# A change to a kernel

A Trainium2 kernel in raw Bass. Each change is traced through the code before it is run; then its result is given, and at the end why.

## The inputs

From the reference program:

~~~python
kernel_name = 'mk_adaln_attn_ffn_d1_seqx_r8_c0a601'
~~~

The reference program's inputs, by name, type and shape:

~~~text
x: float32 [32, 32, 512]
itok_Bx16_0_63: int32 [32, 16]
itok_B_207_1644: int32 [32]
itok_B_8_3872: int32 [32]
L0_cond_Wq: float32 [4096, 512]
L0_cond_Wk: float32 [1024, 512]
L0_cond_Wv: float32 [1024, 512]
L0_cond_Wo: float32 [512, 4096]
L0_cond_q_norm_w: float32 [128]
L0_cond_k_norm_w: float32 [128]
L0_cond_k_cache: float32 [64, 32, 8, 128]
L0_cond_v_cache: float32 [64, 32, 8, 128]
L0_attn_w_qkv: float32 [1536, 512]
L0_attn_q_ln_w: float32 [512]
L0_attn_q_ln_b: float32 [512]
L0_attn_k_ln_w: float32 [512]
L0_attn_k_ln_b: float32 [512]
L0_attn_w_out: float32 [512, 512]
L0_cond2_log_dt: float32 [32]
L0_cond2_C: float32 [32, 64, 2]
L0_cond2_log_A_real: float32 [32, 64]
L0_cond2_A_imag: float32 [32, 64]
L0_cond2_D: float32 [32]
L0_ffn_W_base: float32 [512, 512]
L0_ffn_b_base: float32 [512]
L0_ffn_W_router: float32 [8, 512]
L0_ffn_b_router: float32 [8]
L0_ffn_lora_A: float32 [8, 512, 16]
L0_ffn_lora_B: float32 [8, 16, 512]
~~~

## The kernel

This version passes the check below. Parts that the changes do not touch are left out, as marked.

~~~python
import numpy as np
from contextlib import ExitStack
import concourse.bass as bass
# ... lines 4 to 9 stand in the diff
P = 128
B, S, DM = 32, 32, 512
TOK = B * S
TILES = TOK // P
BPT = P // S
KT = DM // P
HQ, HK, D = 32, 8, 128
REP = HQ // HK
PAGES, PSIZE, NPP = 64, 32, 16
L = NPP * PSIZE
LA = L + S
HALF = HK // 2
# ... lines 22 to 39 left out
LEAD = 16
PI_LOW = 3.1415925
C_ID = 0
C_KEY = C_ID + P
C_ALIBI = C_KEY + L
C_HM = C_ALIBI + NH2 * S
C_FREQ = C_HM + 8
C_LA = C_FREQ + D // 2
C_LB = C_LA + SA
C_REV = C_LB + SB2
C_S = C_REV + KT
# ... lines 51 to 53 left out
def constants():
# ... lines 55 to 60 left out
    bias = slopes[None, :, None].astype(np.float32) * rel[:, None, :].astype(np.float32)
# ... lines 62 to 72 left out
def link_on(eng, sem):
    at = {"from": 0, "base": 0, "n": 0}
    def link(ins):
        at["n"] += 1
        ins.then_inc(sem, 1)
        eng.wait_ge(sem, at["base"] + at["n"])
    def begin(i, each):
        at["from"], at["each"] = at["base"] + at["n"], each
        at["base"], at["n"] = i * each + at["from"], 0
    def end(count):
        assert at["n"] == at["each"], (at["n"], at["each"])
        at["base"], at["n"] = at["from"] + count * at["each"], 0
    link.begin, link.end, link.count = begin, end, lambda: at["base"] + at["n"]
    return link
def row_of(ap, n):
    return bass.AP(ap.tensor, 0, [[0, P], [1, n]])
class Plan:
    pass
def apart(eng, m):
    eng.sem_inc(m.passed, 1)
def build(nc, t):
    ctx = ExitStack()
    with ctx:
        m = Plan()
        ctx.enter_context(nc.allow_non_contiguous_dma(reason="single columns and vectors, a few KB in all"))
        m.sem = lambda name: ctx.enter_context(nc.semaphore(name))
        def scratch(name, shape):
            return nc.dram_tensor(name, shape, F32, kind="Internal").ap()
        def sbuf(name, shape, dt=F32):
            return ctx.enter_context(nc.sbuf_tensor(name, shape, dt))
        m.q_dram = scratch("q_dram", [B, D, HQ * S])
# ... lines 104 to 111 stand in the diff
        m.keys = sbuf("keys", [P, L])[:, :]
        m.small = sbuf("small", [P, 256])
        m.idx = sbuf("idx", [P, 2, B, KT], I32)
        m.idx_now = sbuf("idx_now", [P, 2, KT], I32)
        m.pages = sbuf("pages", [1, B * NPP], I32)
        m.psum = ctx.enter_context(nc.psum_tensor("psum", [P, 8 * 512], F32))
        m.passed = m.sem("passed")
        m.lens = m.small[:, 0:B]
# ... lines 120 to 125 stand in the diff
        convolve(nc, t, m)
        feed_forward(nc, t, m)
def bank(m, i, w=512):
    return m.psum[:, i * 512:i * 512 + w]
def turns_off(nc, link, turn_count, angle, quarter, dst, add):
    link(nc.vector.tensor_scalar(turn_count, angle, 1.0 / TWO_PI, quarter, ALU.mult, ALU.add))
    link(nc.vector.tensor_scalar(turn_count, turn_count, MAGIC, MAGIC, ALU.add, ALU.subtract))
    link(nc.vector.scalar_tensor_tensor(dst, turn_count, -PI_A, angle, ALU.mult, ALU.add))
    link(nc.vector.scalar_tensor_tensor(dst, turn_count, -PI_B, dst, ALU.mult, ALU.add))
# ... lines 135 to 163 stand in the diff
    cfreq = wk[:, 1536:1536 + H2]
    csid = wk[:, 1600:1601]
    eps_rms = wk[:, 1602:1603]
    ssq, rms, rinv = (wk[:, 1616 + 16 * i:1632 + 16 * i] for i in range(3))
    pages_b = wk[:, 2048:2048 + B * NPP].bitcast(I32)
    lens_i = wk[:, 2560:2560 + B].bitcast(I32)
    pos_i = wk[:, 2600:2600 + TILES].bitcast(I32)
# ... lines 171 to 287 stand in the diff
                link(nc.vector.tensor_scalar(m.idx[rows, 0, :, :], by_quarter[rows, :, :, r], float(PSIZE), csid[rows, :],
                                             ALU.mult, ALU.add))
            nc.vector.tensor_scalar(m.idx[:, 1, :, :], m.idx[:, 0, :, :], float(PAGES * PSIZE), None, ALU.add)
            link(nc.vector.tensor_tensor(ang[0].rearrange("p (t d) -> p t d", t=TILES),
                                         poscol.unsqueeze(2).broadcast_to([P, TILES, H2]),
# ... lines 293 to 298 stand in the diff
                for lo in range(2):
                    own = normw[:, w, lo * H2:(lo + 1) * H2].unsqueeze(1).broadcast_to([P, TILES, H2])
                    other = normw[:, w, (1 - lo) * H2:(2 - lo) * H2].unsqueeze(1).broadcast_to([P, TILES, H2])
                    nc.vector.tensor_tensor(rope_t[:, 2 * w, :, lo * H2:(lo + 1) * H2], cos, own, ALU.mult)
# ... lines 303 to 354 stand in the diff
    kg = m.kv[:, 0:2 * KW].rearrange("p (s g h k) -> p s g h k", s=2, g=NPP + 1, h=HALF)
    vg = m.kv[:, 2 * KW:].rearrange("p (s t h d) -> p s t h d", s=2, t=KT + 1, h=HALF)
    q_t = m.qb[:, :].rearrange("p (s h n) -> p s h n", s=2, h=HK)
    tiles = m.wk[:, 0:8 * LA].rearrange("p (s n) -> p s n", s=8)
    mask, masked, probs = tiles[:, 0:2], tiles[:, 2:4], tiles[:, 4:8]
    probs_t = m.wk[:, 8 * LA:].rearrange("p (s n) -> p s n", s=2)
    out_t = m.big[:, :].rearrange("p (h n) -> p h n", h=HQ)
    row_max, bias, row_sum, inv_sum = (m.small[:, 128 + 4 * i:132 + 4 * i] for i in range(4))
    UNITS = B * HK
    PER = 16
    ITERS = UNITS // PER
# ... lines 366 to 383 left out
    with nc.Block() as block:
        @block.sync
        def _(sp):
            regs = [sp.alloc_register(f"page{i}") for i in range(NPP)]
            with sp.Fori(0, ITERS) as it:
                for jh in range(4):
                    hb = 4 * it + jh
                    n = 2 * it + jh // 2
                    slot, half = jh % 2, jh % 2
                    if half == 0:
                        sp.wait_ge(scored, n * HK - HK + LEAD)
                        sp.dma_start(q_t[:, (jh // 2) % 2, :, :].rearrange("p h n -> p (h n)"),
                                     m.q_dram[bass.ds(n, 1), :, :].rearrange("o p n -> p (o n)")).then_inc(q_in[(jh // 2) % 2], 16)
                    sp.wait_ge(scored, hb * HALF - HALF + LEAD)
                    sp.dma_start(kg[:, slot, NPP, :, :].rearrange("p h k -> p (h k)"),
                                 m.k_dram[half, bass.ds(n, 1), :, :].rearrange("o p n -> p (o n)")).then_inc(k_in[slot], 16)
# ... lines 400 to 402 left out
                    for g, page in enumerate(batch_pages):
                        sp.dma_start(kg[:, slot, g, :, :].rearrange("p h k -> p (h k)"),
                                     t["kT"][half, bass.ds(page, 1), :, :].rearrange("o p n -> p (o n)")).then_inc(k_in[slot], 16)
        @block.gpsimd
        def _(pool):
            v_rows = t["v"].rearrange("a g k n -> (a g k) n")
            def gather(hb, n, half):
                slot = half
                pool.wait_ge(summed, hb * HALF - HALF + LEAD)
                nc.gpsimd.tensor_copy(m.idx_now[:, slot, :], m.idx[:, half, bass.ds(n, 1), :].rearrange("p o k -> p (o k)")).then_inc(rows_ready, 1)
                pool.wait_ge(rows_ready, hb + 1)
                apart(pool, m)
                for k in range(KT):
                    pool.indirect_dma_start(out=vg[:, slot, k, :, :].rearrange("p h d -> p (h d)"), out_offset=None, in_=v_rows,
                                            in_offset=bass.IndirectOffsetOnAxis(ap=m.idx_now[:, slot, k:k + 1], axis=0)).then_inc(v_in[slot], 16)
                pool.dma_start(vg[0:S, slot, KT, :, :].rearrange("p h d -> p (h d)"),
                               m.v_dram[half, bass.ds(n * S, S), :]).then_inc(v_in[slot], 16)
# ... lines 420 to 423 left out
        def _(pe):
            for s in (scored, p_turned, summed):
                pe.sem_inc(s, LEAD)
            def scores(it, j):
                u, slot, h = PER * it + j, (j // HALF) % 2, j % HALF
                if j % HK == 0:
                    pe.wait_ge(q_in[(j // HK) % 2], 16 * it + 16)
                if j % HALF == 0:
                    pe.wait_ge(k_in[slot], (2 * it + j // HK) * K_DMAS + K_DMAS)
# ... lines 433 to 435 left out
                nc.tensor.matmul(scores_bank(j)[:, L:LA], lhs, kg[:, slot, NPP, h, :], start=True, stop=True).then_inc(scored, 1)
            def turn(u, j):
                pe.wait_ge(normed, u + 1 + LEAD)
                pe.wait_ge(p_copied, u + LEAD)
                for k in range(KT):
                    nc.tensor.transpose(bank(m, 4)[:, k * P:(k + 1) * P], probs[:, j % 4, k * P:(k + 1) * P], m.ident)
                nc.tensor.transpose(bank(m, 5)[0:S, 0:P], probs[:, j % 4, L:LA], m.ident).then_inc(p_turned, 1)
            def output(it, u, j):
                slot, h = (j // HALF) % 2, j % HALF
                if j % HALF == 0:
                    pe.wait_ge(v_in[slot], (2 * it + j // HK) * V_DMAS + V_DMAS)
# ... lines 447 to 453 left out
            def iteration(it, first):
                for j in range(PER):
                    scores(it, j)
                    if not (first and j < 2):
                        turn(PER * it + j - 2, (j - 2) % PER)
                    if not (first and j < 3):
                        output(it if j >= 3 else it - 1, PER * it + j - 3, (j - 3) % PER)
# ... lines 461 to 469 left out
        def _(dve):
            for s in (maxed, biased, inverted, normed):
                dve.sem_inc(s, LEAD)
            link = link_on(dve, vector_order)
            link(nc.vector.memset(mask[:, :, L:LA], 0.0))
            def normalise(u, j):
                dve.wait_ge(exped, u + 1 + LEAD)
                nc.vector.reciprocal(inv_sum[:, j % 4:j % 4 + 1], row_sum[:, j % 4:j % 4 + 1]).then_inc(inverted, 1)
# ... lines 478 to 480 left out
            def iteration(it, first):
                link.begin(0 if first else it - 1, 2)
                for j in range(PER):
# ... lines 484 to 490 left out
                    nc.vector.tensor_tensor_reduce(out=masked[:, j % 2, :], in0=scores_bank(j), in1=mask[:, j // HK, :], scale=1.0,
                                                   scalar=-3.0e38, op0=ALU.add, op1=ALU.max,
                                                   accum_out=row_max[:, j % 4:j % 4 + 1]).then_inc(maxed, 1)
                    dve.wait_ge(maxed, u + 1 + LEAD)
                    nc.vector.tensor_scalar(bias[:, j % 4:j % 4 + 1], row_max[:, j % 4:j % 4 + 1], -SCALE, None, ALU.mult).then_inc(biased, 1)
# ... lines 496 to 503 left out
        def _(act):
            for s in (exped, p_copied, stored):
                act.sem_inc(s, LEAD)
            def exponentials(u, j):
                act.wait_ge(biased, u + 1 + LEAD)
                act.wait_ge(p_turned, u + 1 - 4 + LEAD)
                nc.scalar.activation(probs[:, j % 4, :], masked[:, j % 2, :], ACT.Exp, bias=bias[:, j % 4:j % 4 + 1], scale=SCALE,
                                     accum_out=row_sum[:, j % 4:j % 4 + 1]).then_inc(exped, 1)
            def copy_turned(u, j):
# ... lines 513 to 515 left out
                nc.scalar.activation(probs_t[0:S, j % 2, L:L + P], bank(m, 5)[0:S, 0:P], ACT.Copy).then_inc(p_copied, 1)
            def store(n, u, j):
                act.wait_ge(summed, u + 1 + LEAD)
                h = j % HK
                nc.scalar.activation(out_t[:, h * REP:(h + 1) * REP, bass.ds(n * S, S)],
                                     bank(m, 6 + j % 2)[:, 0:P].rearrange("p (g s) -> p g s", g=REP), ACT.Copy).then_inc(stored, 1)
            def iteration(it, first):
                for j in range(PER):
                    u = PER * it + j
                    exponentials(u, j)
                    if not (first and j < 2):
                        copy_turned(u - 2, (j - 2) % PER)
                    if not (first and j < 4):
                        store(2 * it + (j - 4) // HK, u - 4, (j - 4) % PER)
# ... lines 530 to 538 left out
def project_out(nc, t, m):
    sem = m.sem
    RING = 4
# ... lines 542 to 564 left out
    with nc.Block() as block:
        @block.sync
        def _(sp):
            with sp.Fori(0, HQ // RING) as it:
                for i in range(RING):
                    sp.wait_ge(head_done, RING * it + i + 1 - RING + LEAD)
                    sp.dma_start(wo[:, i, :], t["wo"][bass.ds(RING * it + i, 1), :, :].rearrange("o p n -> p (o n)")).then_inc(wo_in[i], 16)
            sp.dma_start(m.w_qkv, t["w_qkv"]).then_inc(w_qkv_in, 16)
            sp.wait_ge(w_qkv_in, 16)
        @block.gpsimd
        def _(pool):
            pool.dma_start(log_dt, row_of(t["log_dt"], S)).then_inc(ssm_in, 16)
            for dst, name in ((log_a, "log_a"), (a_im, "a_imag"), (c_re, "c_re"), (c_im, "c_im")):
                pool.dma_start(dst, t[name]).then_inc(ssm_in, 16)
            pool.dma_start(tab[:, 0:SA + SB2], t["consts"][:, C_LA:C_LB + SB2]).then_inc(ssm_in, 16)
            pool.dma_start(quarter, t["consts"][:, C_QTR:C_QTR + 1]).then_inc(ssm_in, 16)
            pool.wait_ge(ssm_in, 16 * 7)
        @block.tensor
        def _(pe):
            pe.sem_inc(head_done, LEAD)
            def heads(it, first, last):
                for i in range(RING):
                    pe.wait_ge(wo_in[i], 16 * it + 16)
                    for n in range(KT):
                        for h in range(HT):
                            rhs = out_t[:, bass.ds(RING * it + i, 1), h * 512:(h + 1) * 512].rearrange("p o n -> p (o n)")
                            ins = nc.tensor.matmul(bank(m, n * HT + h), wo[:, i, n * P:(n + 1) * P], rhs,
                                                   start=first and i == 0, stop=last and i == RING - 1)
                    ins.then_inc(head_done, 1)
            heads(0, True, False)
            with pe.Fori(1, HQ // RING - 1) as it:
                heads(it, False, False)
            heads(HQ // RING - 1, False, True)
        @block.vector
        def _(dve):
# ... lines 600 to 683 left out
        def _(act):
# ... lines 685 to 703 left out
def attend_own(nc, t, m):
    sem = m.sem
    o = KT * TOK
    region = {}
    for name, cols in (("alibi", NH2 * S), ("x", TILES * DM), ("ct", DM), ("qkv", 3 * DM), ("norm", 2 * DM), ("qT", DM), ("kT", DM),
                       ("keys", 4 * 8 * P), ("vals", 4 * 8 * 64), ("soft", NH2 * S), ("pexp", NH2 * S), ("pT", NH2 * S), ("aT", DM),
                       ("w_out", KT * DM), ("um", DM), ("umT", KT * TOK)):
        region[name] = m.big[:, o:o + cols]
# ... lines 712 to 727 left out
    def cols(n):
# ... lines 729 to 762 left out
    with nc.Block() as block:
        @block.sync
        def _(sp):
            sp.dma_start(region["alibi"], t["consts"][:, C_ALIBI:C_ALIBI + NH2 * S]).then_inc(parts_in, 16)
            sp.dma_start(head_mask, t["consts"][:, C_HM:C_HM + 8]).then_inc(parts_in, 16)
            sp.dma_start(ln.rearrange("p w k -> p (w k)"), t["ln"].rearrange("p w k -> p (w k)")).then_inc(parts_in, 16)
            sp.dma_start(skip, row_of(t["d_skip"], S)).then_inc(parts_in, 16)
            sp.dma_start(last_row, t["consts"][:, C_LAST:C_LAST + 1]).then_inc(parts_in, 16)
            sp.dma_start(w_out, t["w_out"]).then_inc(parts_in, 16)
            sp.dma_start(m.x, t["x"].rearrange("(t p) n -> p t n", p=P)).then_inc(parts_in, 16)
            sp.wait_ge(lag_made, 1)
            sp.dma_start(m.lag_dram[:, 0:L].rearrange("s (a b) -> a s b", a=SA), lags[0:SA, :].rearrange("p (s b) -> p s b", s=S)).then_inc(lag_out, 16)
            sp.dma_start(m.lag_dram[:, L:L + P], zero[0:S, :]).then_inc(lag_out, 16)
            sp.wait_ge(lag_out, 32)
        @block.gpsimd
        def _(pool):
# ... lines 779 to 798 left out
        def _(pe):
# ... lines 800 to 806 left out
            def project(tile):
                pe.wait_ge(tile_in, tile + 1 + LEAD)
                for c in range(3):
                    pe.wait_ge(clipped, 3 * tile + c + 1 - 3 + LEAD)
                    for k in range(KT):
                        ins = nc.tensor.matmul(bank(m, QKV + c), ct[:, k, :], m.w_qkv[:, k, c * DM:(c + 1) * DM],
                                               start=(k == 0), stop=(k == KT - 1))
                    ins.then_inc(made, 1)
# ... lines 815 to 861 left out
        def _(act):
# ... lines 863 to 870 left out
            def values(tile):
                act.wait_ge(clipped, 3 * tile + 3 + LEAD)
                act.wait_ge(attended, tile + LEAD)
                for b in range(BPT):
                    for h in range(4):
                        src = qkv[b * S:(b + 1) * S, 2, :].rearrange("p (g h d) -> p g h d", g=8, h=4)[:, :, h, :]
                        ins = nc.scalar.activation(val_blocks[h * S:(h + 1) * S, b, :, h, :], src, ACT.Copy)
                ins.then_inc(vals_ready, 1)
            def tile_steps(tile, last):
                act.wait_ge(qk_turned, tile + 1 + LEAD)
                act.wait_ge(scored, tile + LEAD)
                for k in range(KT):
                    ins = nc.scalar.activation(q_t[:, k, :], bank(m, TR)[:, k * P:(k + 1) * P], ACT.Identity,
                                               scale=ln[:, 0, k:k + 1], bias=ln[:, 1, k:k + 1])
# ... lines 885 to 900 left out
        def _(dve):
# ... lines 902 to 978 left out
def convolve(nc, t, m):
    sem = m.sem
    RING = 4
# ... lines 982 to 997 left out
    with nc.Block() as block:
        @block.sync
        def _(sp):
            sp.dma_start(rev, t["consts"][:, C_REV:C_REV + KT]).then_inc(rev_in, 16)
            with sp.Fori(0, S // RING) as it:
                for i in range(RING):
                    sp.wait_ge(convolved, RING * it + i + 1 - RING + LEAD)
                    src = bass.AP(m.lag_dram.tensor, (RING * it + i) * (L + P), [[1, P], [1, L]])
                    sp.dma_start(toep[:, i, :], src).then_inc(toep_in[i], 16)
# ... lines 1007 to 1009 left out
            sp.dma_start(m.b_base, row_of(t["b_base"], DM)).then_inc(ffn_in, 16)
            sp.dma_start(m.b_router, row_of(t["b_router"], EXP)).then_inc(ffn_in, 16)
            sp.wait_ge(ffn_in, 16 * 5)
        @block.tensor
        def _(pe):
            pe.sem_inc(convolved, LEAD)
            with pe.Fori(0, S // RING) as it:
                for i in range(RING):
                    s = RING * it + i
                    pe.wait_ge(toep_in[i], 16 * it + 16)
                    pe.wait_ge(copied, s + 1 - RING + LEAD)
                    for d in range(KT):
                        ins = nc.tensor.matmul(bank(m, i)[:, d * B:KT * B], toep[:, i, L - (d + 1) * P:L - d * P],
                                               u_t[:, 0:KT - d, :, bass.ds(s, 1)].rearrange("p k b o -> p k (b o)"),
                                               start=(d == 0), stop=(d == KT - 1), skip_group_check=True)
                    ins.then_inc(convolved, 1)
        @block.vector
        def _(dve):
            dve.sem_inc(copied, LEAD)
            link = link_on(dve, order)
            dve.wait_ge(rev_in, 16)
            link(nc.vector.tensor_tensor(mask, rev.unsqueeze(2).broadcast_to([P, KT, B]), m.lens2.unsqueeze(1).broadcast_to([P, KT, B]), ALU.is_lt))
            with dve.Fori(0, S // RING) as it:
                for i in range(RING):
                    s = RING * it + i
                    dve.wait_ge(convolved, s + 1 + LEAD)
                    nc.vector.tensor_tensor(y_t[:, :, :, bass.ds(s, 1)].rearrange("p k b o -> p k (b o)"),
                                            bank(m, i)[:, 0:KT * B].rearrange("p (k b) -> p k b", k=KT), mask, ALU.mult).then_inc(copied, 1)
            dve.wait_ge(copied, S + LEAD)
def feed_forward(nc, t, m):
    sem = m.sem
    o = 0
    def cols(n, slots=2):
# ... lines 1043 to 1057 left out
    with nc.Block() as block:
        @block.scalar
        def _(act):
            for s in (tile_ready, l_copied):
                act.sem_inc(s, LEAD)
            def fetch(tile, j):
                act.wait_ge(based, tile + 1 - 2 + LEAD)
                nc.scalar.activation(y_tile[:, j, :].rearrange("p (k n) -> p k n", k=KT), m.y_t[:, :, bass.ds(tile * P, P)], ACT.Copy).then_inc(tile_ready, 1)
            def lora(tile, j):
                act.wait_ge(l_turned, tile + 1 + LEAD)
                act.wait_ge(summed, tile + 1 - 2 + LEAD)
                nc.scalar.activation(lora_t[:, j, :], bank(m, 6 + j)[:, 0:P], ACT.Copy).then_inc(l_copied, 1)
            def iteration(it, last):
                fetch(2 * it + 1, 1)
                lora(2 * it, 0)
                lora(2 * it + 1, 1)
                if not last:
                    fetch(2 * it + 2, 0)
# ... lines 1076 to 1080 left out
        def _(pe):
            for s in (routed, based, l_turned, summed):
                pe.sem_inc(s, LEAD)
            with pe.Fori(0, TILES // 2) as it:
                for j in range(2):
# ... lines 1086 to 1096 left out
                    nc.tensor.transpose(bank(m, 6 + j)[:, 0:P], lora_w[:, j, :], m.ident).then_inc(l_turned, 1)
# ... lines 1098 to 1100 left out
        def _(dve):
            for s in (weighted, finished):
                dve.sem_inc(s, LEAD)
            tt, ts = nc.vector.tensor_tensor, nc.vector.tensor_scalar
            link = link_on(dve, order)
            with dve.Fori(0, TILES // 2) as it:
                link.begin(it, 2 * 9)
                for j in range(2):
# ... lines 1109 to 1123 left out
                    tt(lora_w[:, j, :].rearrange("p (e r) -> p e r", e=EXP), bank(m, 4 + j)[:, EXP:RL].rearrange("p (e r) -> p e r", e=EXP),
                       w.unsqueeze(2).broadcast_to([P, EXP, RANK]), ALU.mult).then_inc(weighted, 1)
# ... lines 1126 to 1129 left out
                    tt(result[:, j, :], rest[:, j, :], bank(m, 2 * j), ALU.add).then_inc(finished, 1)
            link.end(TILES // 2)
        @block.sync
        def _(sp):
            for s in out_done:
                sp.sem_inc(s, 16)
            with sp.Fori(0, TILES // 2) as it:
                for j in range(2):
                    sp.wait_ge(finished, 2 * it + j + 1 + LEAD)
                    sp.dma_start(t["out"][bass.ds((2 * it + j) * P, P), :], result[:, j, :]).then_inc(out_done[j], 16)
            for s in out_done:
                sp.wait_ge(s, 16 * (TILES // 2) + 16)
def layouts(i):
    def kt(w):
        return w.reshape(w.shape[0], KT, P).transpose(2, 1, 0)
    x = i["x"].reshape(TOK, DM)
    back = i["L0_ffn_W_base"][:, :].reshape(DM, KT, P)[:, :, ::-1].transpose(2, 1, 0)
    router = i["L0_ffn_W_router"].reshape(EXP, KT, P)[:, :, ::-1].transpose(2, 1, 0)
    lora = i["L0_ffn_lora_A"].transpose(0, 2, 1).reshape(ER, KT, P)[:, :, ::-1].transpose(2, 1, 0)
    twice = lambda a: np.concatenate([a, a], 0)
    return {
# ... lines 1151 to 1157 stand in the diff
        "wo": i["L0_cond_Wo"].reshape(DM, HQ, D).transpose(1, 2, 0),
        "w_qkv": kt(i["L0_attn_w_qkv"]), "w_out": kt(i["L0_attn_w_out"]),
        "ln": np.stack([i["L0_attn_" + n].reshape(KT, P).T for n in ("q_ln_w", "q_ln_b", "k_ln_w", "k_ln_b")], 1),
        "log_dt": i["L0_cond2_log_dt"], "log_a": twice(i["L0_cond2_log_A_real"].T), "a_imag": twice(i["L0_cond2_A_imag"].T),
        "c_re": twice(i["L0_cond2_C"][:, :, 0].T), "c_im": twice(i["L0_cond2_C"][:, :, 1].T), "d_skip": i["L0_cond2_D"],
        "w_base": back, "b_base": i["L0_ffn_b_base"], "w_rl": np.concatenate([router, lora], 2),
        "b_router": i["L0_ffn_b_router"], "lora_b": i["L0_ffn_lora_B"].reshape(ER, DM),
# ... lines 1165 to 1176 left out
~~~

## The check

Each version is built for the chip and then run in the instruction-level simulator with its race detector on. The run must end, and the outputs must be finite and agree with the reference within bounds. A version can fail by a data race, a semaphore race, a deadlock, NaN or inf, wrong values, a read of memory that it has not written, or a refusal by the build. The simulator fills memory that was never written with NaN and refuses most reads of bytes that still belong to an earlier tile.

## Change 1, to the kernel above

~~~diff
--- before.py
+++ after.py
@@ -4,6 +4,7 @@
 from concourse import mybir
 F32 = mybir.dt.float32
 I32 = mybir.dt.int32
+F32R = mybir.dt.float32r
 ALU = mybir.AluOpType
 ACT = mybir.ActivationFunctionType
 AX = mybir.AxisListType
@@ -104,8 +105,6 @@
         m.k_dram = scratch("k_dram", [2, B, D, HALF * S])
         m.v_dram = scratch("v_dram", [2, TOK, HALF * D])
         m.lag_dram = scratch("lag_dram", [S, L + P])
-        m.big = sbuf("big", [P, HQ * TOK])
-        m.kv = sbuf("kv", [P, 2 * (NPP + 1) * HALF * S + 2 * (KT + 1) * HALF * D])
         m.qb = sbuf("qb", [P, 2 * HQ * S])
         m.wk = sbuf("wk", [P, 8 * LA + 2 * 5 * P])
         m.ident = sbuf("ident", [P, P])[:, :]
@@ -120,6 +119,8 @@
         m.lens2_rows = m.small[:, 40:40 + TILES]
         m.lens2 = m.small[:, 96:96 + B]
         project_all(nc, t, m)
+        m.big = sbuf("big", [P, HQ * TOK])
+        m.kv = sbuf("kv", [P, 2 * (NPP + 1) * HALF * S + 2 * (KT + 1) * HALF * D])
         attend_pages(nc, t, m)
         project_out(nc, t, m)
         attend_own(nc, t, m)
@@ -135,29 +136,32 @@
     link(nc.vector.scalar_tensor_tensor(dst, turn_count, -PI_C, dst, ALU.mult, ALU.add))
     link(nc.vector.tensor_scalar(dst, dst, add, PI_LOW, ALU.add, ALU.min))
     return nc.vector.tensor_scalar(dst, dst, -PI_LOW, None, ALU.max)
+def exact(ap):
+    return ap.bitcast(F32R)
 def project_all(nc, t, m):
     sem = m.sem
     CQ = HQ * D // 512
     CK = HK * D // 512
     CH = CQ + 2 * CK
-    ROPE = CQ + CK
-    RING = 5
-    USES = ROPE // RING
+    PAIR = 2 * TILES
+    VU = CK * TILES
+    UNITS = (CQ + CK) * TILES
+    ITERS = CQ // 2
+    LAG = 3
+    RING = 4
     H2 = D // 2
-    big, kv, qb, wk = m.big, m.kv, m.qb, m.wk
-    o = KT * CH * 512
-    w1 = big[:, 0:o].rearrange("p (k n) -> p k n", k=KT)
-    x_tile = big[:, o:o + 2 * DM].rearrange("p (s k n) -> p s k n", s=2, k=KT)
-    o += 2 * DM
-    rope_t = big[:, o:o + 4 * TILES * D].rearrange("p (w t d) -> p w t d", w=4, t=TILES)
-    o += 4 * TILES * D
-    raw = big[:, o:o + RING * 512].rearrange("p (s n) -> p s n", s=RING)
-    roped = kv[:, 0:5 * 512].rearrange("p (s n) -> p s n", s=RING)
-    stage_q = kv[:, 5 * 512:10 * 512].rearrange("p (s n) -> p s n", s=RING)
-    stage_v = kv[:, 10 * 512:12 * 512].rearrange("p (s n) -> p s n", s=2)
-    prod_s = kv[:, 12 * 512:14 * 512].rearrange("p (s n) -> p s n", s=2)
-    junk = kv[:, 14 * 512:15 * 512]
     AW = TILES * H2
+    qb, wk = m.qb, m.wk
+    scope = ExitStack()
+    def region(name, shape):
+        return scope.enter_context(nc.sbuf_tensor(name, [P] + shape, F32))
+    x_high, x_low = region("x_high", [TILES, DM]), region("x_low", [TILES, DM])
+    w_high, w_low = region("w1_high", [2, KT * 512]), region("w1_low", [2, KT * 512])
+    w_raw, x_raw = region("w1_raw", [2, KT * 512]), region("x_raw", [TILES, DM])
+    rope_t = region("rope_tables", [4, TILES, D])
+    raw, roped = region("raw", [RING, 512]), region("roped", [RING, 512])
+    stage_q, stage_v = region("stage_q", [RING, 512]), region("stage_v", [RING, 512])
+    prod_s, junk = region("prod_s", [2, 512]), region("junk", [512])
     ang = [qb[:, i * AW:(i + 1) * AW] for i in range(4)]
     cs = wk[:, 0:2 * AW].rearrange("p (w n) -> p w n", w=2)
     normw = wk[:, 2 * AW:2 * AW + 2 * D].rearrange("p (w d) -> p w d", w=2)
@@ -171,117 +175,182 @@
     len2_i = wk[:, 2608:2608 + TILES].bitcast(I32)
     len2b_i = wk[:, 2616:2616 + B].bitcast(I32)
     poscol = wk[:, 2660:2660 + TILES]
-    tables_in, w_in = sem("tables_in"), sem("w_in")
-    x_in = [sem("x_in0"), sem("x_in1")]
+    tables_in = sem("tables_in")
+    x_in = [sem(f"x_in{i}") for i in range(TILES)]
+    w_in = [sem("w_in0"), sem("w_in1")]
+    x_high_ready, x_low_ready = sem("x_high_ready"), sem("x_low_ready")
+    w_high_ready, w_low_ready = sem("w_high_ready"), sem("w_low_ready")
     vector_order, scalar_order = sem("vector_order1"), sem("scalar_order1")
     angles_ready, trig_ready = sem("angles_ready"), sem("trig_ready")
     projected = sem("projected")
+    released = sem("released")
     norms_ready = sem("norms_ready")
-    released = sem("released")
     rotated = sem("rotated")
+    scaled = sem("scaled")
     turned = sem("turned")
     staged = sem("staged")
     q_out = [sem(f"q_out{i}") for i in range(RING)]
-    v_out = [sem(f"v_out{i}") for i in range(CK)]
+    v_out = [sem(f"v_out{i}") for i in range(RING)]
     TABLES = 16 * (8 + 2 * BPT + 2)
-    with nc.Block() as block:
-        @block.gpsimd
-        def _(pool):
-            with pool.Fori(0, TILES // 2) as it:
-                for j in range(2):
-                    pool.wait_ge(projected, CH * (2 * it + j) + LEAD - CH)
-                    pool.dma_start(x_tile[:, j, :, :].rearrange("p k n -> p (k n)"),
-                                   t["xT"][bass.ds(2 * it + j, 1), :, :].rearrange("o p n -> p (o n)")).then_inc(x_in[j], 16)
+    def chunk_of(it, i):
+        return CK + 2 * it + i // TILES
+    with scope, nc.Block() as block:
         @block.sync
         def _(sp):
             for i in range(RING):
                 sp.sem_inc(q_out[i], 16)
-            for i in range(CK):
                 sp.sem_inc(v_out[i], 16)
-            sp.dma_start(m.ident, t["consts"][:, C_ID:C_ID + P]).then_inc(tables_in, 16)
-            sp.dma_start(m.keys, t["consts"][:, C_KEY:C_KEY + L]).then_inc(tables_in, 16)
-            sp.dma_start(cfreq, t["consts"][:, C_FREQ:C_FREQ + H2]).then_inc(tables_in, 16)
-            sp.dma_start(csid, t["consts"][:, C_S:C_S + 1]).then_inc(tables_in, 16)
-            for w, name in enumerate(("q_norm", "k_norm")):
-                sp.dma_start(normw[:, w, :], row_of(t[name], D)).then_inc(tables_in, 16)
-            sp.dma_start(lens_i, row_of(t["lens"], B)).then_inc(tables_in, 16)
-            sp.dma_start(len2b_i, row_of(t["lens2"], B)).then_inc(tables_in, 16)
+            def load_weights(c, slot):
+                sp.dma_start(w_raw[:, slot, :], t["w1"][bass.ds(c, 1), :, :].rearrange("o p n -> p (o n)")).then_inc(w_in[slot], 16)
+            def load_x(tile):
+                sp.dma_start(x_raw[:, tile, :], t["xT"][tile, :, :]).then_inc(x_in[tile], 16)
+            load_x(0)
+            load_weights(0, 0)
+            for tile in range(1, TILES):
+                load_x(tile)
+            load_weights(1, 1)
+            for u in range(VU):
+                if u % TILES == 1:
+                    c = u // TILES + 2
+                    sp.wait_ge(w_low_ready, KT * (c - 1))
+                    load_weights(c, c % 2)
+                sp.wait_ge(released, u + 1 + LEAD)
+                sp.dma_start(m.v_dram[u // TILES, (u % TILES) * P:(u % TILES + 1) * P, :], stage_v[:, u % RING, :]).then_inc(v_out[u % RING], 16)
+            def iteration(it, keys):
+                for i in range(PAIR):
+                    tile, c = i % TILES, 2 * it + i // TILES
+                    if tile == 1 and not keys:
+                        sp.wait_ge(w_low_ready, KT * (c + CK + 1))
+                        load_weights(c + CK + 2, (CK + i // TILES) % 2)
+                    sp.wait_ge(staged, PAIR * it + i + 1 + LEAD)
+                    src = stage_q[:, i % RING, :].rearrange("p (b n) -> p b n", b=BPT)
+                    rows = slice(tile * BPT, (tile + 1) * BPT)
+                    dst = m.k_dram[i // TILES, rows, :, :] if keys else m.q_dram[rows, :, bass.ds(c * P, P)]
+                    sp.dma_start(dst.rearrange("b p n -> p b n"), src).then_inc(q_out[i % RING], 16)
+            with sp.Fori(0, ITERS) as it:
+                iteration(it, False)
+            iteration(ITERS, True)
+            for i in range(RING):
+                sp.wait_ge(q_out[i], 16 + 16 * UNITS // RING)
+                sp.wait_ge(v_out[i], 16 + 16 * VU // RING)
+        @block.gpsimd
+        def _(pool):
+            pool.sem_inc(scaled, LEAD)
+            pool.dma_start(m.ident, t["consts"][:, C_ID:C_ID + P]).then_inc(tables_in, 16)
             for b in range(BPT):
                 for dst, name in ((pos_i, "lens"), (len2_i, "lens2")):
-                    sp.dma_start(dst[b * S:(b + 1) * S, :],
-                                 bass.AP(t[name].tensor, b, [[0, S], [BPT, TILES]])).then_inc(tables_in, 16)
-            sp.dma_start(pages_b, row_of(t["table"], B * NPP)).then_inc(tables_in, 16)
-            sp.dma_start(m.pages[:, :], bass.AP(t["table"].tensor, 0, [[0, 1], [1, B * NPP]])).then_inc(tables_in, 16)
-            for k in range(KT):
-                sp.dma_start(w1[:, k, :], t["w1"][:, k, :]).then_inc(w_in, 16)
-            with sp.Fori(0, TILES // 2) as it:
-                for j in range(2):
-                    b0 = (2 * it + j) * BPT
-                    for c in range(CH):
-                        if c < ROPE:
-                            sp.wait_ge(staged, (2 * it + j) * ROPE + c + 1 + LEAD)
-                            src = stage_q[:, c % RING, :].rearrange("p (b n) -> p b n", b=BPT)
-                            if c < CQ:
-                                dst = m.q_dram[bass.ds(b0, BPT), :, c * P:(c + 1) * P]
-                            else:
-                                dst = m.k_dram[c - CQ, bass.ds(b0, BPT), :, :]
-                            sp.dma_start(dst.rearrange("b p n -> p b n"), src).then_inc(q_out[c % RING], 16)
-                        else:
-                            sp.wait_ge(released, (2 * it + j) * CH + c + 1 + LEAD)
-                            sp.dma_start(m.v_dram[c - ROPE, bass.ds((2 * it + j) * P, P), :],
-                                         stage_v[:, c - ROPE, :]).then_inc(v_out[c - ROPE], 16)
-            for i in range(RING):
-                sp.wait_ge(q_out[i], 16 + 16 * USES * TILES)
-            for i in range(CK):
-                sp.wait_ge(v_out[i], 16 + 16 * TILES)
+                    pool.dma_start(dst[b * S:(b + 1) * S, :],
+                                   bass.AP(t[name].tensor, b, [[0, S], [BPT, TILES]])).then_inc(tables_in, 16)
+            pool.dma_start(csid, t["consts"][:, C_S:C_S + 1]).then_inc(tables_in, 16)
+            pool.dma_start(cfreq, t["consts"][:, C_FREQ:C_FREQ + H2]).then_inc(tables_in, 16)
+            for w, name in enumerate(("q_norm", "k_norm")):
+                pool.dma_start(normw[:, w, :], row_of(t[name], D)).then_inc(tables_in, 16)
+            pool.dma_start(lens_i, row_of(t["lens"], B)).then_inc(tables_in, 16)
+            pool.dma_start(len2b_i, row_of(t["lens2"], B)).then_inc(tables_in, 16)
+            pool.dma_start(pages_b, row_of(t["table"], B * NPP)).then_inc(tables_in, 16)
+            pool.dma_start(m.keys, t["consts"][:, C_KEY:C_KEY + L]).then_inc(tables_in, 16)
+            pool.dma_start(m.pages[:, :], bass.AP(t["table"].tensor, 0, [[0, 1], [1, B * NPP]])).then_inc(tables_in, 16)
+            with pool.Fori(0, ITERS + 1) as it:
+                for i in range(PAIR):
+                    pool.wait_ge(rotated, PAIR * it + i + 1 + LEAD)
+                    pool.wait_ge(turned, PAIR * it + i + 1 - RING + LEAD)
+                    apart(pool, m)
+                    g = i % RING
+                    for h in range(4):
+                        ins = nc.gpsimd.tensor_scalar(roped[:, g, h * P:(h + 1) * P], raw[:, g, h * P:(h + 1) * P],
+                                                      rinv[:, 4 * g + h:4 * g + h + 1], 1.0, ALU.mult, ALU.mult)
+                    ins.then_inc(scaled, 1)
         @block.scalar
         def _(act):
-            act.sem_inc(norms_ready, LEAD)
-            act.sem_inc(staged, LEAD)
-            act.sem_inc(released, LEAD)
-            act.wait_ge(angles_ready, 1)
-            nc.scalar.activation(cs[:, 0, :], ang[1], ACT.Sin).then_inc(trig_ready, 1)
-            act.wait_ge(angles_ready, 2)
-            nc.scalar.activation(cs[:, 1, :], ang[2], ACT.Sin).then_inc(trig_ready, 1)
+            for s in (released, norms_ready, staged):
+                act.sem_inc(s, LEAD)
+            def split_x(tile):
+                act.wait_ge(x_in[tile], 16)
+                nc.scalar.activation(exact(x_high[:, tile, :]), x_raw[:, tile, :], ACT.Copy).then_inc(x_high_ready, 1)
+            def split_weights(uses, slot, k):
+                act.wait_ge(w_in[slot], 16 * uses)
+                cols = slice(k * 512, (k + 1) * 512)
+                nc.scalar.activation(exact(w_high[:, slot, cols]), w_raw[:, slot, cols], ACT.Copy).then_inc(w_high_ready, 1)
+            split_x(0)
+            for k in range(KT):
+                split_weights(1, 0, k)
+            for tile in range(1, TILES // 2):
+                split_x(tile)
+            for u in range(VU):
+                act.wait_ge(projected, u + 1 + LEAD)
+                act.wait_ge(v_out[u % RING], 16 * (u // RING) + 16)
+                nc.scalar.activation(stage_v[:, u % RING, :], bank(m, u % RING), ACT.Copy).then_inc(released, 1)
+                if u < TILES // 2:
+                    split_x(u + TILES // 2)
+                c, tile = u // TILES, u % TILES
+                if tile % 2 == 1:
+                    split_weights((c + 1) // 2 + 1, (c + 1) % 2, tile // 2)
+                if u == VU // 2 + 2:
+                    act.wait_ge(angles_ready, 1)
+                    nc.scalar.activation(cs[:, 0, :], ang[1], ACT.Sin).then_inc(trig_ready, 1)
+                    act.wait_ge(angles_ready, 2)
+                    nc.scalar.activation(cs[:, 1, :], ang[2], ACT.Sin).then_inc(trig_ready, 1)
             link = link_on(act, scalar_order)
-            with act.Fori(0, TILES // 2) as it:
-                link.begin(it, 2 * ROPE)
-                for j in range(2):
-                    for c in range(CH):
-                        u, r = (2 * it + j) * CH + c, (2 * it + j) * ROPE + c
-                        act.wait_ge(projected, u + 1 + LEAD)
-                        if c >= ROPE:
-                            act.wait_ge(v_out[c - ROPE], (2 * it + j) * 16 + 16)
-                            nc.scalar.activation(stage_v[:, c - ROPE, :], bank(m, c % 3), ACT.Copy).then_inc(released, 1)
-                        else:
-                            act.wait_ge(rotated, r + 1 - RING + LEAD)
-                            nc.scalar.activation(raw[:, c % RING, :], bank(m, c % 3), ACT.Copy).then_inc(released, 1)
-                            act.wait_ge(released, u + 1 + LEAD)
-                            g = c % 4
-                            for h in range(4):
-                                ins = nc.scalar.activation(junk[:, h * P:(h + 1) * P], raw[:, c % RING, h * P:(h + 1) * P],
-                                                           ACT.Square, accum_out=ssq[:, 4 * g + h:4 * g + h + 1])
-                            link(ins)
-                            nc.scalar.activation(rms[:, 4 * g:4 * g + 4], ssq[:, 4 * g:4 * g + 4], ACT.Sqrt,
-                                                 scale=1.0 / D, bias=eps_rms).then_inc(norms_ready, 1)
-                        if c >= 2:
-                            e = c - 2
-                            act.wait_ge(turned, (2 * it + j) * ROPE + e + 1 + LEAD)
-                            act.wait_ge(q_out[e % RING], ((2 * it + j) * USES + e // RING) * 16 + 16)
-                            nc.scalar.activation(
-                                stage_q[:, e % RING, :].rearrange("p (b h s) -> p h b s", b=BPT, h=4),
-                                bank(m, 3 + e % 2).rearrange("p (h b s) -> p h b s", h=4, b=BPT), ACT.Copy).then_inc(staged, 1)
-                link.end(TILES // 2)
+            def release(it, i, last):
+                r, g = PAIR * it + i, i % RING
+                act.wait_ge(projected, VU + r + 1 + LEAD)
+                act.wait_ge(scaled, r + 1 - RING + LEAD)
+                nc.scalar.activation(raw[:, g, :], bank(m, g), ACT.Copy).then_inc(released, 1)
+                act.wait_ge(released, VU + r + 1 + LEAD)
+                for h in range(4):
+                    ins = nc.scalar.activation(junk[:, h * P:(h + 1) * P], raw[:, g, h * P:(h + 1) * P],
+                                               ACT.Square, accum_out=ssq[:, 4 * g + h:4 * g + h + 1])
+                link(ins)
+                nc.scalar.activation(rms[:, 4 * g:4 * g + 4], ssq[:, 4 * g:4 * g + 4], ACT.Sqrt,
+                                     scale=1.0 / D, bias=eps_rms).then_inc(norms_ready, 1)
+                if i % 2 == 0 and not (last and i >= TILES):
+                    c = CK + i // TILES + 1
+                    split_weights(it + c // 2 + 1, c % 2, (i % TILES) // 2)
+            def stage(it, i):
+                act.wait_ge(turned, PAIR * it + i + 1 + LEAD)
+                act.wait_ge(q_out[i % RING], (PAIR // RING * it + i // RING) * 16 + 16)
+                nc.scalar.activation(
+                    stage_q[:, i % RING, :].rearrange("p (b h s) -> p h b s", b=BPT, h=4),
+                    bank(m, 4 + i % RING).rearrange("p (h b s) -> p h b s", h=4, b=BPT), ACT.Copy).then_inc(staged, 1)
+            def iteration(it, last):
+                for i in range(PAIR):
+                    ahead = i + LAG
+                    if ahead < PAIR:
+                        release(it, ahead, last)
+                    elif not last:
+                        release(it + 1, ahead - PAIR, False)
+                    stage(it, i)
+            for i in range(LAG):
+                release(0, i, False)
+            with act.Fori(0, ITERS) as it:
+                link.begin(it, PAIR)
+                iteration(it, False)
+            link.end(ITERS)
+            iteration(ITERS, True)
         @block.vector
         def _(dve):
             dve.sem_inc(rotated, LEAD)
             link = link_on(dve, vector_order)
+            def split_x(tile):
+                dve.wait_ge(x_high_ready, tile + 1)
+                nc.vector.tensor_tensor(exact(x_low[:, tile, :]), x_raw[:, tile, :], x_high[:, tile, :], ALU.subtract).then_inc(x_low_ready, 1)
+            def split_weights(c, slot, k):
+                dve.wait_ge(w_high_ready, KT * c + k + 1)
+                cols = slice(k * 512, (k + 1) * 512)
+                nc.vector.tensor_tensor(exact(w_low[:, slot, cols]), w_raw[:, slot, cols], w_high[:, slot, cols], ALU.subtract).then_inc(w_low_ready, 1)
+            split_x(0)
+            for k in range(KT):
+                split_weights(0, 0, k)
+            for tile in range(1, TILES // 2):
+                split_x(tile)
             dve.wait_ge(tables_in, TABLES)
             nc.vector.memset(eps_rms, EPS_RMS)
             nc.vector.tensor_copy(m.lens, lens_i)
             nc.vector.tensor_copy(m.lens2, len2b_i)
             nc.vector.tensor_copy(m.lens2_rows, len2_i)
             link(nc.vector.tensor_scalar(poscol, pos_i, csid, None, ALU.add))
+            for tile in range(TILES // 2, TILES):
+                split_x(tile)
             by_quarter = pages_b.rearrange("p (b k r) -> p b k r", b=B, r=BPT)
             for r in range(BPT):
                 rows = slice(r * S, (r + 1) * S)
@@ -293,6 +362,8 @@
                                          cfreq.unsqueeze(1).broadcast_to([P, TILES, H2]), ALU.mult))
             for quarter, dst in ((0.0, ang[1]), (0.25, ang[2])):
                 turns_off(nc, link, ang[3], ang[0], quarter, dst, quarter * TWO_PI).then_inc(angles_ready, 1)
+            for k in range(KT):
+                split_weights(1, 1, k)
             dve.wait_ge(trig_ready, 2)
             sin, cos = (cs[:, i, :].rearrange("p (t d) -> p t d", t=TILES) for i in range(2))
             for w in range(2):
@@ -303,52 +374,74 @@
                     link(nc.vector.tensor_tensor(rope_t[:, 2 * w + 1, :, lo * H2:(lo + 1) * H2], sin, other, ALU.mult))
                 half_s = rope_t[:, 2 * w + 1, :, 0:H2]
                 link(nc.vector.tensor_scalar(half_s, half_s, -1.0, None, ALU.mult))
-            with dve.Fori(0, TILES // 2) as it:
-                link.begin(it, 2 * ROPE * 4)
-                for j in range(2):
-                    for c in range(ROPE):
-                        r = (2 * it + j) * ROPE + c
-                        w = 0 if c < CQ else 1
-                        dve.wait_ge(released, (2 * it + j) * CH + c + 1 + LEAD)
-                        rot = raw[:, c % RING, :].rearrange("p (h d) -> p h d", h=4)
-                        ps = prod_s[:, c % 2, :].rearrange("p (h d) -> p h d", h=4)
-                        cos_t, sin_t = (rope_t[:, 2 * w + i, bass.ds(2 * it + j, 1), :] for i in range(2))
-                        nc.vector.tensor_tensor(ps[:, :, 0:H2], rot[:, :, H2:D], sin_t[:, :, 0:H2].broadcast_to([P, 4, H2]), ALU.mult)
-                        link(nc.vector.tensor_tensor(ps[:, :, H2:D], rot[:, :, 0:H2], sin_t[:, :, H2:D].broadcast_to([P, 4, H2]), ALU.mult))
-                        dve.wait_ge(norms_ready, r + 1 + LEAD)
-                        link(nc.vector.tensor_tensor(rot, rot, cos_t.broadcast_to([P, 4, D]), ALU.mult))
-                        link(nc.vector.tensor_tensor(raw[:, c % RING, :], raw[:, c % RING, :], prod_s[:, c % 2, :], ALU.add))
-                        g = c % 4
-                        link(nc.vector.reciprocal(rinv[:, 4 * g:4 * g + 4], rms[:, 4 * g:4 * g + 4]))
-                        dve.wait_ge(turned, r + 1 - RING + LEAD)
-                        nc.vector.tensor_tensor(roped[:, c % RING, :].rearrange("p (h d) -> p h d", h=4), rot,
-                                                rinv[:, 4 * g:4 * g + 4].unsqueeze(2).broadcast_to([P, 4, D]),
-                                                ALU.mult).then_inc(rotated, 1)
-                link.end(TILES // 2)
+            for k in range(KT):
+                split_weights(2, 0, k)
+            def rotate(it, i, w):
+                r, tile, g = PAIR * it + i, i % TILES, i % RING
+                dve.wait_ge(released, VU + r + 1 + LEAD)
+                rot = raw[:, g, :].rearrange("p (h d) -> p h d", h=4)
+                ps = prod_s[:, i % 2, :].rearrange("p (h d) -> p h d", h=4)
+                cos_t, sin_t = (rope_t[:, 2 * w + n, tile:tile + 1, :] for n in range(2))
+                nc.vector.tensor_tensor(ps[:, :, 0:H2], rot[:, :, H2:D], sin_t[:, :, 0:H2].broadcast_to([P, 4, H2]), ALU.mult)
+                link(nc.vector.tensor_tensor(ps[:, :, H2:D], rot[:, :, 0:H2], sin_t[:, :, H2:D].broadcast_to([P, 4, H2]), ALU.mult))
+                dve.wait_ge(norms_ready, r + 1 + LEAD)
+                nc.vector.reciprocal(rinv[:, 4 * g:4 * g + 4], rms[:, 4 * g:4 * g + 4])
+                link(nc.vector.tensor_tensor(rot, rot, cos_t.broadcast_to([P, 4, D]), ALU.mult))
+                nc.vector.tensor_tensor(raw[:, g, :], raw[:, g, :], prod_s[:, i % 2, :], ALU.add).then_inc(rotated, 1)
+            def iteration(it, w):
+                for i in range(PAIR):
+                    rotate(it, i, w)
+                    if i % 2 == 0 and not (w == 1 and i >= TILES):
+                        c = chunk_of(it, i) + 1
+                        split_weights(c, (CK + i // TILES + 1) % 2, (i % TILES) // 2)
+            with dve.Fori(0, ITERS) as it:
+                link.begin(it, 2 * PAIR)
+                iteration(it, 0)
+            link.end(ITERS)
+            iteration(ITERS, 1)
         @block.tensor
         def _(pe):
             pe.sem_inc(projected, LEAD)
             pe.sem_inc(turned, LEAD)
-            pe.wait_ge(w_in, 16 * KT)
+            def project(u, tile, slot, c, first):
+                if first:
+                    pe.wait_ge(x_low_ready, tile + 1)
+                if tile == 0:
+                    pe.wait_ge(w_low_ready, KT * c + KT)
+                pe.wait_ge(released, u + 1 - RING + LEAD)
+                out = bank(m, tile % RING)
+                for k in range(KT):
+                    xk, wk_ = slice(k * P, (k + 1) * P), slice(k * 512, (k + 1) * 512)
+                    nc.tensor.matmul(out, exact(x_high[:, tile, xk]), exact(w_high[:, slot, wk_]), start=(k == 0), stop=False)
+                    nc.tensor.matmul(out, exact(x_high[:, tile, xk]), exact(w_low[:, slot, wk_]), start=False, stop=False)
+                    ins = nc.tensor.matmul(out, exact(x_low[:, tile, xk]), exact(w_high[:, slot, wk_]), start=False, stop=(k == KT - 1))
+                ins.then_inc(projected, 1)
+            def rope_unit(it, i):
+                project(VU + PAIR * it + i, i % TILES, (CK + i // TILES) % 2, chunk_of(it, i), False)
+            def turn(it, i):
+                r = PAIR * it + i
+                pe.wait_ge(scaled, r + 1 + LEAD)
+                pe.wait_ge(staged, r + 1 - RING + LEAD)
+                for h in range(4):
+                    ins = nc.tensor.transpose(bank(m, 4 + i % RING)[:, h * P:(h + 1) * P],
+                                              roped[:, i % RING, h * P:(h + 1) * P], m.ident)
+                ins.then_inc(turned, 1)
+            def iteration(it, last):
+                for i in range(PAIR):
+                    ahead = i + LAG
+                    if ahead < PAIR:
+                        rope_unit(it, ahead)
+                    elif not last:
+                        rope_unit(it + 1, ahead - PAIR)
+                    turn(it, i)
+            for u in range(VU):
+                project(u, u % TILES, u // TILES, u // TILES, u < TILES)
+            for i in range(LAG):
+                rope_unit(0, i)
             pe.wait_ge(tables_in, TABLES)
-            with pe.Fori(0, TILES // 2) as it:
-                for j in range(2):
-                    pe.wait_ge(x_in[j], 16 * it + 16)
-                    for c in range(CH):
-                        pe.wait_ge(released, (2 * it + j) * CH + c + 1 - 3 + LEAD)
-                        for k in range(KT):
-                            ins = nc.tensor.matmul(bank(m, c % 3), x_tile[:, j, k, :], w1[:, k, c * 512:(c + 1) * 512],
-                                                   start=(k == 0), stop=(k == KT - 1))
-                        ins.then_inc(projected, 1)
-                        if c >= 2:
-                            e = c - 2
-                            r = (2 * it + j) * ROPE + e
-                            pe.wait_ge(rotated, r + 1 + LEAD)
-                            pe.wait_ge(staged, r + 1 - 2 + LEAD)
-                            for h in range(4):
-                                ins = nc.tensor.transpose(bank(m, 3 + e % 2)[:, h * P:(h + 1) * P],
-                                                          roped[:, e % RING, h * P:(h + 1) * P], m.ident)
-                            ins.then_inc(turned, 1)
+            with pe.Fori(0, ITERS) as it:
+                iteration(it, False)
+            iteration(ITERS, True)
 def attend_pages(nc, t, m):
     sem = m.sem
     KW = (NPP + 1) * HALF * S
@@ -1151,7 +1244,8 @@
         "x": x,
         "xT": x.reshape(TILES, P, KT, P).transpose(0, 3, 2, 1).reshape(TILES, P, DM),
         "table": i["itok_Bx16_0_63"], "lens": i["itok_B_207_1644"], "lens2": i["itok_B_8_3872"],
-        "w1": kt(np.concatenate([i["L0_cond_Wq"], i["L0_cond_Wk"], i["L0_cond_Wv"]], 0)),
+        "w1": kt(np.concatenate([i["L0_cond_Wv"], i["L0_cond_Wq"], i["L0_cond_Wk"]], 0)).reshape(P, KT, -1, 512)
+              .transpose(2, 0, 1, 3).reshape(-1, P, KT * 512),
         "q_norm": i["L0_cond_q_norm_w"], "k_norm": i["L0_cond_k_norm_w"],
         "kT": i["L0_cond_k_cache"].reshape(PAGES, PSIZE, 2, HALF, D).transpose(2, 0, 4, 3, 1).reshape(2, PAGES, D, HALF * PSIZE),
         "v": i["L0_cond_v_cache"].reshape(PAGES, PSIZE, 2, HALF * D).transpose(2, 0, 1, 3),
~~~

### Trace

1. The diff in order.
   - Adds `F32R`.
   - Moves the allocation of `m.big` and `m.kv` to after `project_all`.
   - Adds `exact`, a bitcast to F32R. New constants are PAIR=16, VU=16, UNITS=80, ITERS=4, LAG=3, RING=4.
   - Scoped SBUF regions replace views of `big` and `kv`.
   - New semaphores: `x_in[8]`, `w_in[2]`, the high/low ready ones, `scaled`, `v_out[4]`.
   - sync: loads x and weight chunks in two slots, stores V, Q and K.
   - gpsimd: 18 table DMAs, then scaling `raw` into `roped`.
   - scalar: high splits, PSUM evacuation, norms, staging to `stage_q`.
   - vector: low splits, tables, rotation.
   - tensor: three F32R products per k into banks 0-3, transposes into banks 4-7.
   - layout: `w1` becomes V,Q,K chunks of [P, 2048].

2. Space. The six split/raw regions are 4096 floats each, 96 KiB. `rope_tables` is 16 KiB, four rings of 8 KiB are 32 KiB, `prod_s` and `junk` 6 KiB: 150 KiB. Persistent buffers are qb 8 KiB, wk 22 KiB and about 6.5 KiB of small ones, so about 187 KiB against roughly 208 KiB in the Trainium skill's SBUF page. After the scope, big 128 KiB plus kv 37 KiB gives the same total as before.

3. Lifetime of the regions. In `with scope, nc.Block()` the block leaves first, then the regions are freed. Can a DMA still touch them? sync ends by waiting `q_out` for 16+320 and `v_out` for 16+64. Each slot has 20 and 4 stores, so both are exact. `x_in` and `w_in` are all waited for by scalar, `tables_in` by vector and tensor. No transfer outlives the block.

4. Table count. TABLES = 16*(8+8+2) = 16*18. DMAs: ident 1, positions and lens2 8, csid, cfreq, two norms, lens, len2b, pages_b, keys, m.pages: 18. Exact.

5. Layout. `kt(...)` is [P, 4, 6144]. It is reshaped to [P,4,12,512], then transposed to [12,P,4,512] and flattened. Chunks 0-1 are V, 2-9 Q, 10-11 K. `chunk_of(it,i)` = 2+2*it+i//8 gives 2,3 on trip 0, 6,7 on trip 2 and 10,11 in the tail. The Q destination column is (2*it+i//8)*128, inside 1024 for 0..7. The tail writes `k_dram[0]` and `k_dram[1]`. Correct.

6. `w_raw` reuse. Chunk 2 is loaded in slot 0 at u=1 after `w_low_ready` 4, chunk 3 at u=9 after 8. On trip 0, i=1 waits 12 and loads chunk 4, i=9 waits 16 and loads chunk 5. On trip 3 the waits are 36 and 40 for chunks 10 and 11. Each low split follows its high split through `w_high_ready`, so both readers are done. One load per `w_in` semaphore is in flight.

7. Scalar use counts. Chunk c needs c//2+1 loads of its slot. u=1..7 odd: chunk 1, uses 1, slot 1. u=9..15: chunk 2, uses 2, slot 0. `release(0,0)`: c=3, uses 2, slot 1. `release(0,8)`: c=4, uses 3, slot 0. Tail it=4, i=0: chunk 11, uses 6, slot 1. All agree. Vector's `split_weights` index `chunk_of+1` gives 3,4 and finally 11, with slots 1,0 and 1.

8. Does a high split overwrite weights that TensorE reads? Chunk 2 goes to slot 0 at u=9, after `projected >= 10+LEAD`; chunk 0 ended at unit 8. Chunk 4 starts at r=8 after `projected` VU+9; chunk 2 was r=0..7. The low splits wait for these high splits, so `w_low` has the same protection. TensorE waits `w_low_ready, KT*c + KT` at tile 0, which also covers the high half. Closed.

9. x. TensorE waits `x_low_ready, tile+1` for the first eight units. Scalar makes high tiles 0..3 early and 4..7 at u=0..3; vector makes the low ones in that order. Unit 4 needs low tile 4. Of TensorE, scalar needs only `projected` 1; vector waits for the tables DMAs and `x_high_ready`. No cycle.

10. The V phase's wait chain. Unit 8 needs `w_low_ready` 8; vector produces it before waiting `trig_ready`. Scalar does Sin at u=10, after `angles_ready`, which vector has given. Unit 10 needs nothing later from vector. Chunk 2's low split then follows the rope tables and unit 16 waits for it. It proceeds.

11. PSUM. Projection u uses bank u%4 and waits `released` u-3, which is the read of unit u-4. Transposes use bank 4+r%4 and wait `staged` r-3. The bank sets are disjoint, and with these waits and scalar's waits on `projected` and `turned` two engines never share one unordered. Accumulation: the first product has `start` at k=0, the last `stop` at k=3, one group per bank. This meets the PSUM page of the Trainium skill.

12. `raw`, `rms` and `rinv`, slot r%4. Scalar writes `raw` after `scaled` r-3, when gpsimd has finished unit r-4. Vector's in-place multiply waits `norms_ready` r+1, after the squares are linked. `rinv` is rewritten after `released` r+1, which again follows `scaled` of r-4. The reciprocal has no increment of its own. The linked multiply follows it on VectorE, a strict FIFO in the Trainium skill's TensorE page, and `rotated` comes after that link. The final add reads linked values. `prod_s` has two slots and each unit's two links separate reuse.

13. gpsimd. Four `tensor_scalar` read SBUF `raw` and [P,1] `rinv` and write SBUF `roped`; PSUM is not touched. Only the fourth increments `scaled`. Could another core lag? The GPSIMD page says an instruction completes when all eight cores are done, and each core is FIFO over its own partitions. `roped` is reused after `turned` r-3. Closed.

14. Link arithmetic. Scalar has 3 links before the loop, then `begin(it,16)` gives base 3+16*it. Each trip has 13+3 = 16 releases, so the assertion holds. `end(4)` leaves 67 and the tail adds 13: 80. Vector has 2 links per unit, 32 per trip, equal to `2 * PAIR`.

15. Rope phase progress. TensorE does r+3, then turn r. At r=8 it needs `w_low_ready` 16, from vector after rotate 6, from release 6. Release 6 needs `scaled` of unit 2 and follows stage 2, whose turn 2 precedes unit 8. At r=16 it needs 20, after rotate 14; release 14 needs scaling of unit 10 and stage 10, both before turn 13. Chunk 5's load follows staged 8, while scalar needs it only before stage 13. `stage` waits `q_out` (4*it+i//4)*16+16, the previous store of that slot: r=4 needs 32. No cycle.

16. F32R operands. Every `x_high`, `x_low`, `w_high`, `w_low` is written through `exact(...)` and read so by the matmul. The lows are raw minus rounded high. High·high + high·low + low·high drops only the low·low term, so accuracy holds. Transposes stay F32 with F32 `ident`.

17. Initial increments. `scaled` LEAD comes from gpsimd, `released`, `norms_ready` and `staged` from scalar, each its only source. The smallest waits (13) are met by LEAD alone and later ones need true completions. `tables_in` precedes TensorE's first use of `ident`.

18. Weighing. Counts, slots, layouts and space all close. The riskiest new access is scalar overwriting `w_high` in use by TensorE, closed by `act.wait_ge(projected, VU + r + 1 + LEAD)`. The remaining doubt is a builder rule about F32R operands. The forecast is a pass.

Verdict before the run: it passes the check (chance of passing: 84 in 100).

### Result

The version passed the check.

## Why change 1 passed

A near version deadlocked:

~~~text
DeadlockException: Deadlock detected!
simulate(): machine quiescent with 6 timeline(s) still parked — deadlock:
  Core 0: DVE waits for ACT, ACT waits for PE, PE waits for DVE.
  The program has branches, so an instruction said to be still to come may never run.
  Core 0: DVE is stuck at I-1401 (TensorTensor, kernel.py:340): w_high_ready (Sem114) is 14 and must be >= 15. ACT I-676 (Activation, kernel.py:273) adds 1 on each pass of its loop, and ACT is stuck in that loop at I-745; 11 more instructions would add to it.
[cut]
~~~

From that version to this one:

~~~diff
--- before.py
+++ after.py
@@ -292,5 +292,5 @@
                     nc.scalar.activation(cs[:, 1, :], ang[2], ACT.Sin).then_inc(trig_ready, 1)
             link = link_on(act, scalar_order)
-            def release(it, i):
+            def release(it, i, last):
                 r, g = PAIR * it + i, i % RING
                 act.wait_ge(projected, VU + r + 1 + LEAD)
@@ -304,4 +304,7 @@
                 nc.scalar.activation(rms[:, 4 * g:4 * g + 4], ssq[:, 4 * g:4 * g + 4], ACT.Sqrt,
                                      scale=1.0 / D, bias=eps_rms).then_inc(norms_ready, 1)
+                if i % 2 == 0 and not (last and i >= TILES):
+                    c = CK + i // TILES + 1
+                    split_weights(it + c // 2 + 1, c % 2, (i % TILES) // 2)
             def stage(it, i):
                 act.wait_ge(turned, PAIR * it + i + 1 + LEAD)
@@ -314,13 +317,10 @@
                     ahead = i + LAG
                     if ahead < PAIR:
-                        release(it, ahead)
+                        release(it, ahead, last)
                     elif not last:
-                        release(it + 1, ahead - PAIR)
+                        release(it + 1, ahead - PAIR, False)
                     stage(it, i)
-                    if i % 2 == 1 and not (last and i >= TILES):
-                        n = (CK + i // TILES + 1) % 2
-                        split_weights(it + (CK + i // TILES + 1) // 2 + 1, n, (i % TILES) // 2)
             for i in range(LAG):
-                release(0, i)
+                release(0, i, False)
             with act.Fori(0, ITERS) as it:
                 link.begin(it, PAIR)
@@ -392,5 +392,5 @@
                 for i in range(PAIR):
                     rotate(it, i, w)
-                    if i % 2 == 1 and not (w == 1 and i >= TILES):
+                    if i % 2 == 0 and not (w == 1 and i >= TILES):
                         c = chunk_of(it, i) + 1
                         split_weights(c, (CK + i // TILES + 1) % 2, (i % TILES) // 2)
~~~

The weak place is the handoff between weight chunks. TensorE issues `rope_unit(0, 8)` at i=5, before `turn(0, 5)`. Unit 8 is tile 0 of chunk 3, so `pe.wait_ge(w_low_ready, KT * c + KT)` asks for 16.

In this version `release` carries `split_weights(it + c // 2 + 1, c % 2, (i % TILES) // 2)` at even i. The last quarter of chunk 3 is therefore made in `release(0, 6)`, which scalar issues at i=3 and which needs nothing later than unit 6. Vector's matching low split follows `rotate` of unit 6. Neither needs unit 8.

The near version split after `stage(it, i)` at odd i. Quarters 0 and 1 came at i=1 and 3, so `w_high_ready` was 12+2 = 14. Quarter 2 stood behind `release(0, 8)` and `stage(0, 5)`, and both need TensorE to get past unit 8. TensorE waited for low splits, and vector waited for 4*3+2+1 = 15. The message prints exactly 14 and 15, and the cycle DVE, ACT, PE. Scalar's stuck instruction is likely the `projected` wait in `release(0, 8)`. Vector's move from odd to even i was not what broke the cycle: its fourth quarter would follow `rotate` of unit 7, which also comes before unit 8. That combination was not run. The rule comes from the code: each queue issues in order, so a producer must not sit behind a wait that its consumer can meet only with that product.

On a chip. No chip run of this version is shown, and a pass in the simulator leaves that open.

The trace in hindsight. The forecast was right. Step 15 decided it: it follows the need of unit 8 for `w_low_ready` 16 back to release 6, and does the same for unit 16 and release 14. Those counts hold on a recount.

Step 8 is false in "chunk 0 ended at unit 8": chunk 0 is units 0 to 7, so it ended at unit 7. The protection it claims still holds, since the first overwrite of slot 0 follows the `projected` wait of unit 9.

The pass settles step 18's doubt about a builder rule on F32R operands, and confirms for this check the link assertions of step 14 and the space of step 2. No step rested on left-out lines.

To carry over. When work that feeds a double-buffered operand is interleaved into software-pipelined engine loops, write out each queue's order around the buffer switch, with the lookahead included. Check that the last feeding piece is issued before any wait that needs the first consumer of the new buffer.
